# A change to a kernel

A Trainium2 kernel in raw Bass. Each change is traced through the code before it is run; then its result is given, and at the end why.

## The inputs

From the reference program:

~~~python
kernel_name = 'mk_gnn_resnorm_d4_gnn_r32_20a787'
~~~

The reference program's inputs, by name, type and shape:

~~~text
x: float32 [6250, 64]
src: int32 [100000]
dst: int32 [100000]
edge_attr_32: float32 [100000, 32]
edge_type_2: int32 [100000]
L0_gnn_relation_emb: float32 [2, 64]
L0_gnn_att_w: float32 [128, 1]
L0_gnn_att_b: float32 [1]
L0_gnn_W_w: float32 [64, 64]
L0_gnn_W_b: float32 [64]
L1_gnn_W_std: float32 [64, 64]
L1_gnn_a_src_std: float32 [64]
L1_gnn_a_dst_std: float32 [64]
L1_gnn_b_std: float32 [64]
L1_gnn_W_skip: float32 [128, 64]
L1_gnn_a_src_skip: float32 [64]
L1_gnn_a_dst_skip: float32 [64]
L1_gnn_b_skip: float32 [64]
L2_gnn_Wq: float32 [64, 64]
L2_gnn_bq: float32 [64]
L2_gnn_Wk: float32 [64, 64]
L2_gnn_bk: float32 [64]
L2_gnn_Wf: float32 [64, 64]
L2_gnn_bf: float32 [64]
L3_gnn_Wq: float32 [3, 64, 64]
L3_gnn_Wk: float32 [3, 64, 64]
L3_gnn_Wv: float32 [3, 64, 64]
L3_gnn_Wo: float32 [3, 64, 64]
L3_gnn_We: float32 [3, 32, 4]
L3_gnn_Wem: float32 [3, 160, 32]
L3_gnn_bem: float32 [3, 32]
L3_gnn_gn: float32 [3, 64]
L3_gnn_bn: float32 [3, 64]
L3_gnn_ge: float32 [3, 32]
L3_gnn_be: float32 [3, 32]
~~~

## The kernel

This version passes the check below. Parts that the changes do not touch are left out, as marked.

~~~python
from contextlib import ExitStack, contextmanager
import math
import numpy as np
import concourse.bass as bass
from concourse import mybir
F32 = mybir.dt.float32
I32 = mybir.dt.int32
BF16 = mybir.dt.bfloat16
F32R = mybir.dt.float32r
ALU = mybir.AluOpType
ACT = mybir.ActivationFunctionType
AX = mybir.AxisListType
P = 128
N, E, D, DE, NH = 6250, 100000, 64, 32, 4
C = -(-N // P)
NP = P * C
K = 28
CHUNKS = 28
KT = K * CHUNKS
# ... lines 20 to 22 left out
REP = 4
# ... lines 24 to 27 left out
class Link:
    def __init__(self, eng, sem, base=0):
        self.eng, self.sem, self.base, self.n = eng, sem, base, 0
    def __call__(self, ins):
        self.n += 1
        ins.then_inc(self.sem, 1)
        self.eng.wait_ge(self.sem, self.base + self.n)
# ... lines 35 to 71 left out
    def signals(self, names, pairs="", prefix=""):
# ... lines 73 to 75 left out
    def sbuf(self, name, shape, dtype=F32):
        return self.ctx.enter_context(scratch(self.nc, name, shape, dtype))
# ... lines 78 to 106 left out
def bc(ap, n):
    return ap.unsqueeze(len(ap.shape)).to_broadcast([*ap.shape, n])
def mid(ap, n):
    return ap.unsqueeze(1).to_broadcast([ap.shape[0], n, ap.shape[1]])
def flat(ap):
    return ap.rearrange("p a b -> p (a b)")
MASK_ROWS = 16
PE_COLS = 8
ADDED = K - PE_COLS
# ... lines 116 to 118 left out
COLUMN_RING = 2
NG = 7
KEY_W = KT // NG
# ... lines 122 to 132 left out
    return (work, later), (halves, dict(pairs=[P, 2, ADDED, P], hot_pe=[P, PE_COLS, P], heads=[P, 2, PE_COLS, D]))
# ... lines 134 to 137 left out
        halves, pairs = ph.shared("hots", *hots)
        later.update(pairs)
        later["b_rows"] = ph.sbuf("b_rows", [P, 2, K, D])[:]
        first, keys = ph.shared("keys", dict(turn=[P, KT], turned=[P, NG, P]), dict(keys=[P, K, P]))
# ... lines 142 to 144 left out
        later.update(sc_neg=ph.sbuf("sc_neg", [P, CHUNKS, PE_COLS])[:], sc_c=ph.sbuf("sc_c", [P, CHUNKS, PE_COLS])[:],
                     sc_s=ph.sbuf("sc_s", [P, CHUNKS, PE_COLS])[:], sc_rel=ph.sbuf("sc_rel", [P, CHUNKS, PE_COLS])[:])
        banks = ph.psum("banks", [P, 8, 512])[:]
        g.key = ph.sbuf("key", [P, KT])
        g.ones = ph.sbuf("ones", [P, P])
        g.before, g.after = ph.sbuf("before", [P, P]), ph.sbuf("after", [P, P])
        ph.now = ph.block(drained=False)
# ... lines 152 to 159 left out
    b_rows, turn, turned, sc_neg, sc_c, sc_s, sc_rel = (later[n] for n in "b_rows turn turned sc_neg sc_c sc_s sc_rel".split())
# ... lines 161 to 174 left out
    zeros = ph.sbuf("zeros", [P, 1568])
# ... lines 176 to 241 left out
        gp.iota(kpos, [[1, KT]], base=0, channel_multiplier=KT).then_inc(s["pool_link"], 1)
# ... lines 243 to 249 left out
        link = Link(v, s["dve_link"])
# ... lines 251 to 310 left out
        for part, ids in enumerate((hi_f, lo_f)):
# ... lines 312 to 397 left out
    KG = [(k, k + 4) for k in range(0, ADDED, 4)]
# ... lines 399 to 405 left out
    b_rows, pairs, earlier, sums, prod, keys = (tiles[n] for n in "b_rows pairs earlier sums prod keys".split())
    found_d, member_c, member_s, xa, hot_pe, heads = (
        tiles[n] for n in "found_d member_c member_s xa hot_pe heads".split())
    sc_neg, sc_c, sc_s, sc_rel = (tiles[n] for n in "sc_neg sc_c sc_s sc_rel".split())
    b_f = ph.sbuf("b_f", [P, 2, D, K])
# ... lines 411 to 419 left out
    dot = ph.sbuf("dot", [P, C])
    prime = ph.sbuf("prime", [1, 2 * REP])
    found = ph.sbuf("found", [P, PE_COLS])
# ... lines 423 to 436 left out
    LINKS = 11
# ... lines 438 to 582 left out
        def add_column(q0, i, end=False):
# ... lines 584 to 617 left out
        act.sem_inc(s["b_turned"], 1)
# ... lines 619 to 696 left out
        gp.wait_ge(s["x_spread"], 16 * C)
GC = C // NG
# ... lines 699 to 708 stand in the diff
SET = C // SETS
RING = 6
# ... lines 711 to 717 stand in the diff
    R = D + 2 * H
    TW = {"gat": D + 2, "dot": 2 * D, "multi": 2 * D + DE if update else 2 * D}[kind]
    BW = {"gat": 1, "dot": D, "multi": D + DE if update else D}[kind]
    EW = DE if kind == "multi" else 1
    tiles = dict(b_f=[P, 2, BW, K], values=[P, 2, R, K], state=[P, K, R], e_rows=[P, 2, K, EW],
# ... lines 723 to 731 stand in the diff
    return dict(rows=[P, 2, K, TW]), tiles
class Picks:
    def __init__(self, nc, g, ph, kind, ahead, cols=None):
# ... lines 735 to 741 stand in the diff
            self.hot = ph.sbuf("hot", [P, 2, X // 2, SETS, P], F32R)
            self.pair = ph.sbuf("pair", [P, 2, SETS, KF, SET], F32R)
        else:
            self.hot = ph.sbuf("hot", [P, 2, X, SETS, P], F32R)
            self.pair = g.pair
# ... lines 747 to 753 stand in the diff
    act.wait_ge(pk.s["keys_loaded"], 16 * n)
    for j in range(SETS):
        last = nc.scalar.activation(pk.hot[:, place, :, j, :], pk.keys[:], ACT.Abs,
                                    bias=g.row[:, j * SET:j * SET + 1], scale=-1.0)
    last.then_inc(pk.s["hot_link"], 1)
def one_hots_end(nc, act, pk, n, place):
    X = pk.X
    act.wait_ge(pk.s["hot_link"], n)
    for i0, i1 in ((0, X // 2), (X // 2, X)):
        part = pk.hot[:, place, i0:i1].rearrange("p x s e -> p (x s e)")
        last = nc.scalar.activation(part, part, ACT.Relu, bias=1.0, scale=-1.0)
    last.then_inc(pk.s["hot_made"], 1)
def half_hots(nc, g, act, pk, n, m, first=False):
    if not first:
        act.wait_ge(pk.s["cols_done"], pk.X * (n - 2) + 2 * (m + 1))
    act.wait_ge(pk.s["keys_loaded"], 16 * n)
    for j in range(SETS):
        last = nc.scalar.activation(pk.hot[:, m, :, j, :], pk.keys[:, 2 * m:2 * m + 2, :], ACT.Abs,
                                    bias=g.row[:, j * SET:j * SET + 1], scale=-1.0)
# ... lines 773 to 778 stand in the diff
    link(nc.vector.tensor_scalar(heads.bitcast(I32), part.bitcast(I32), HIGH, None, ALU.bitwise_and))
    nc.vector.tensor_copy(pk.pair[:, 0, j].rearrange("p w c -> p c w"), heads)
    nc.vector.tensor_tensor(pk.pair[:, 1, j].rearrange("p w c -> p c w"), part, heads,
                            ALU.subtract).then_inc(pk.s["pairs_made"], 1)
    v.wait_ge(pk.s["pairs_made"], j + 1)
# ... lines 784 to 786 left out
def edges(nc, g, ph, banks, rows, tiles, ready, kind, pk=None, a=None, update=False, clear=None, ahead=0, cols=None):
    H = NH if kind == "multi" else 1
    FZ = D + H
    R = FZ + H
# ... lines 791 to 795 left out
    BW = spread.shape[1]
    seed0 = D + 1 if kind == "gat" else 0
    states = g.d_e72 if kind == "multi" else g.d_e66
    multi = kind == "multi"
    EW = DE if multi else 1
    G4 = K // 4
    HALVES = ((0, 4), (4, G4))
    wide_rows = kind != "gat"
    MR = SPREAD_ROWS if wide_rows else 1
# ... lines 805 to 812 stand in the diff
        SCANS = [(f, min(f + FR, FZ), 0) for f in range(0, FZ, FR)]
    FA = SCANS[len(SCANS) // 2 - 1][1]
    X = pk.X if pk else 0
    EARLY = X // 2
    KG = K - X
    s = ph.signals("pool_steps sp_steps we_read state_init dve_link logits_done exps_done loaded e_turned e_copied "
# ... lines 819 to 833 stand in the diff
    given = ph.sbuf("given", [P, FZ])
    carry = ph.sbuf("carry", [P, D]) if kind != "gat" else None
# ... lines 836 to 839 left out
    stat = ph.sbuf("stat", [P, 2, K])
# ... lines 841 to 858 stand in the diff
    ps_eT, ps_em, ps_both, ps_same, ps_w, ps_keep = (
        banks[:, 0], banks[:, 1:3], banks[:, 1:4], banks[:, 5, 256:], banks[:, 5], banks[:, 6:8])
    if kind == "gat":
# ... lines 862 to 865 left out
    weights = ps_w[:, 0:H * K].rearrange("p (h k) -> p h k", k=K)
    keep_z = ps_w[:, H * K:2 * H * K].rearrange("p (h k) -> p h k", k=K)
# ... lines 868 to 876 stand in the diff
    block = ph.now
    def pairs(eng, body):
        with eng.Fori(0, LOOPS - 1 if X else LOOPS) as t:
            for b in range(2):
                body(t, b, True)
        if X:
            for b in range(2):
                body(LOOPS - 1, b, False)
    @block.sync
    def _(sp):
        if multi:
            sp.dma_start(w_cat[:], a["w_cat"]).then_inc(s["loaded"], 16)
            if not update:
# ... lines 890 to 896 stand in the diff
            sp.wait_ge(s["zeros_set"], 1)
        sp.wait_ge(ready["spread_done"], 16 * C)
        if update:
            sp.dma_start(em_rows[:, 0], edge_rows(g.d_em)[:, 0:K, :]).then_inc(s["em_loaded"][0], 16)
        for c in range(2):
            if c:
                sp.wait_ge(s["b_turned"], c)
            sp.dma_start(b_rows[:], edge_rows(spread)[:, c * K:c * K + K, :]).then_inc(s["b_loaded"], 16)
        def one(t, b, more):
            chunk = 2 * t + b
            cols = bass.ds(chunk * K, K)
            if multi:
# ... lines 909 to 911 left out
                sp.dma_start(e_rows[:, b], edge_rows(g.d_edge)[:, cols, :]).then_inc(s["e_loaded"][b], 16)
            sp.wait_ge(s["b_turned"], chunk + 2)
            sp.dma_start(b_rows[:], edge_rows_after(spread, 2 * K)[:, cols, :]).then_inc(s["b_loaded"], 16)
            if update:
                sp.sem_inc(s["sp_steps"], 1)
                sp.wait_ge(s["norm_filled"], chunk + 1)
# ... lines 918 to 924 stand in the diff
                    sp.wait_ge(picks["hot_made"], chunk + AH + 3)
                    sp.dma_start(keys, step_keys(g, X, chunk + AH + 4 + AT)).then_inc(picks["keys_loaded"], 16)
            if clear is not None:
                sp.dma_start(edge_rows(clear)[:, cols, :], mid(zeros[:], K)).then_inc(s["e_stored"][b], 16)
# ... lines 929 to 934 left out
        if update:
            sp.wait_ge(s["em_loaded"][0], 16 * (CHUNKS + 1))
# ... lines 937 to 940 left out
    def _(gp):
# ... lines 942 to 951 left out
        with gp.Fori(1 if X else 0, LOOPS) as t:
            for b in range(2):
                gather(t, b, KG)
        gp.wait_ge(ready["spread_done"], 16 * C)
# ... lines 956 to 978 stand in the diff
            act.wait_ge(s["em_copied"], chunk + 2)
            act.dma_start(edge_rows(g.d_em)[:, cols, :], em_out[:]).then_inc(s["em_stored"][0], 16)
        def turn_b(chunk, b):
# ... lines 982 to 988 stand in the diff
            if update:
# ... lines 990 to 995 stand in the diff
        for b in range(2):
# ... lines 997 to 1002 stand in the diff
            if dot and (more or b == 0):
                half_hots(nc, g, act, pk, chunk + 2, 1)
            if multi and not update:
                turn_e(chunk)
            if update:
# ... lines 1008 to 1010 left out
                nc.scalar.activation(sq[:], norm, ACT.Square).then_inc(s["squared"], 1)
# ... lines 1012 to 1015 left out
                act.dma_start(edge_rows(g.d_edge)[:, cols, :], e_rows[:, b]).then_inc(s["e_stored"][b], 16)
            if wide_rows:
                act.wait_ge(s["q_done"], chunk + 1)
# ... lines 1019 to 1025 stand in the diff
            if multi:
                nc.scalar.activation(keep_z[:, :, 1:], factors[:, 0, :, 1:], ACT.Exp)
            nc.scalar.activation(first_f[:], factors[:, 0, :, 0], ACT.Exp).then_inc(s["exps_done"], 1)
            for h in range(H):
                wide = nc.scalar.activation(keep[:, h * FR:(h + 1) * FR, 1:], mid(factors[:, 0, h, 1:], FR), ACT.Exp)
# ... lines 1031 to 1037 stand in the diff
            else:
                act.wait_ge(s["spread_done"], (PARTS + 1) * (chunk + 1) + 1)
            if update:
# ... lines 1041 to 1046 left out
            nc.scalar.copy(state[:, :, FA:], values[:, b, FA:, :].rearrange("p f k -> p k f")).then_inc(s["states_turned"], 1)
            act.wait_ge(s["states_turned"], chunk + 3)
# ... lines 1049 to 1054 stand in the diff
        act.wait_ge(s["stored"], 16 * (CHUNKS + 1))
        for b in range(2):
            if update:
                act.wait_ge(s["e_stored"][b], 16 * (LOOPS + 1))
        if multi:
            act.wait_ge(s["em_stored"][0], 16 * (CHUNKS + 1))
    @block.tensor
    def _(pe):
        def columns(n, place, first=False):
            pe.wait_ge(picks["hot_made"], n)
            for i in range(X):
# ... lines 1066 to 1070 left out
                for j in range(SETS):
                    for part in range(2):
                        mm = nc.tensor.matmul(ps_cols[i], hot[:, place, i, j, :], flat(g.pair[:, part, j]),
                                              start=(j, part) == (0, 0), stop=(j, part) == (SETS - 1, 1))
                mm.then_inc(picks["cols_done"], 1)
        def wide_columns(n, first=False):
            for i in range(X):
                pe.wait_ge(picks["hot_made"], 2 * (n - 1) + i // 2 + 1)
                if not first or i >= 2:
                    pe.wait_ge(picks["cols_taken"], X * (n - 1) + i - 1)
                for h in range(2):
                    for j in range(SETS):
                        for part in range(2):
                            mm = nc.tensor.matmul(ps_cols[i][:, h], hot[:, i // 2, i % 2, j, :],
# ... lines 1085 to 1091 stand in the diff
                for b in range(2):
                    wide_columns(2 * t + b + 2)
            wide_columns(CHUNKS)
            pe.wait_ge(picks["cols_taken"], X * CHUNKS)
        elif X:
            pe.wait_ge(picks["pairs_made"], SETS)
# ... lines 1098 to 1103 left out
        def join_tails():
            pe.wait_ge(s["tails_wide"], 1)
            if multi:
                pe.wait_ge(s["em_copied"], CHUNKS + 1)
            nc.tensor.transpose(ps_t[0:FZ, 0:P], g.tail[:, 0:FZ], g.ident[:])
            nc.tensor.transpose(ps_t[0:FZ, P:2 * P], wide[:], g.ident[:]).then_inc(s["tails_turned"], 1)
            pe.wait_ge(s["tails_joined"], 1)
            nc.tensor.transpose(ps_b[:, 0:FZ], sm[:, 0:P], g.ident[0:FZ, 0:FZ])
            nc.tensor.transpose(ps_b[:, FZ:2 * FZ], mx[:, 0:P], g.ident[0:FZ, 0:FZ]).then_inc(s["tails_given"], 1)
        if not multi:
            join_tails()
# ... lines 1115 to 1123 stand in the diff
                mm.then_inc(s["e_turned"], 1)
        def sums(chunk, b, round_):
            pe.wait_ge(s["em_copied"], chunk + 1)
# ... lines 1127 to 1131 left out
            for i, (q0, q1) in enumerate(HALVES):
                mm = nc.tensor.matmul(ps_em[:, i, 0:(q1 - q0) * P], g.ident[:], em_rows[:, 0, 4 * q0:4 * q1, :],
                                      start=False, stop=False)
            mm.then_inc(s["norm_filled"], 1)
            pe.wait_ge(s["gathered"][b], 16 * KG * (round_ + 1))
            for i, (q0, q1) in enumerate(HALVES):
# ... lines 1138 to 1143 stand in the diff
                if update:
                    sums(chunk, b, t)
                    pe.wait_ge(s["e_ready"][b], t + 1)
                else:
                    pe.wait_ge(s["e_loaded"][b], 16 * (t + 1))
                turn(chunk, b)
                pe.wait_ge(s["em_copied"], chunk + 1)
                for i, q0, q1 in THIRDS:
                    for q in range(q0, q1):
                        if q % 4 == 0:
                            pe.wait_ge(s["e_copied"], 2 * chunk + q // 4 + 1)
                        mm = nc.tensor.matmul(ps_both[:, i, (q - q0) * (16 + P):(q - q0 + 1) * (16 + P)], e_T[:, q, :], w_cat[:],
# ... lines 1156 to 1162 stand in the diff
            if i == 0:
                link(nc.vector.tensor_tensor(member[:], mid(g.iota[:, 0:SET], X),
                                             bc(g.in_set[:, n + AT - 1, PICKED - X:], SET), ALU.is_equal))
            v.wait_ge(picks["cols_done"], X * (n - 1) + i + 1)
            nc.vector.tensor_tensor(found.rearrange("p (h w) c -> p h w c", h=2),
                                    ps_cols[i].rearrange("p h (w c) -> p h w c", c=SET),
                                    member[:, i].unsqueeze(1).unsqueeze(1).to_broadcast([P, 2, HALF, SET]),
# ... lines 1170 to 1175 stand in the diff
                                             ALU.is_equal))
            for i in range(i0, i1):
                v.wait_ge(picks["cols_done"], X * (n - 1) + i + 1)
                nc.vector.tensor_tensor(found[:, i - i0], ps_cols[i].rearrange("p (w c) -> p w c", c=SET),
                                        mid(member[:, i], TW), ALU.mult).then_inc(picks["cols_taken"], 1)
            v.wait_ge(picks["cols_taken"], X * (n - 1) + i1)
# ... lines 1182 to 1185 left out
            v.sem_inc(s["rows_used"][b], 1)
        if dot:
# ... lines 1188 to 1194 stand in the diff
            nc.vector.memset(zeros[:], 0.0).then_inc(s["zeros_set"], 1)
        nc.vector.memset(maxima[:], -BIG)
        nc.vector.memset(values[:, 1], 0.0)
# ... lines 1198 to 1205 left out
        v.sem_inc(s["em_copied"], 1)
# ... lines 1207 to 1209 left out
        def spread_value(chunk, b, start, before):
            v.wait_ge(s["b_turned"], chunk + 1)
            first = b_f[:, b, :, 0]
# ... lines 1213 to 1215 left out
            part = flat(b_f[:, b])
# ... lines 1217 to 1226 left out
        def spread_q(b, i):
            for f0 in range(0, HEAD_ROWS, MR):
                last = nc.vector.tensor_tensor_scan(ps_q[:, f0 * K:(f0 + MR) * K], ps_same[:, 0:MR * K],
# ... lines 1230 to 1237 left out
        def first_em(chunk, b, before):
            v.wait_ge(s["b_turned"], chunk + 1)
            first = b_f[:, b, D:, 0]
            nc.vector.scalar_tensor_tensor(first, before, g.same[:, bass.ds(chunk * K, 1)], first,
                                           ALU.mult, ALU.add).then_inc(s["em_first"], 1)
        def spread_em(chunk, b):
            v.wait_ge(s["em_first"], chunk + 1)
            v.wait_ge(s["mask_ready"], chunk + 1)
            for f0 in range(D, BW, MR):
# ... lines 1247 to 1253 stand in the diff
                take(n, 0, at, 0, EARLY, link)
                take(n, 0, at, EARLY, X, link)
            take(AH + 1, 0, KG, 0, EARLY, link)
            v.wait_ge(ready["spread_done"], 16 * C)
            v.wait_ge(ready["seeded"], 16)
        if wide_rows:
            nc.vector.tensor_copy(carry[:], g.seed[:, 0:D]).then_inc(s["carried"], 1)
        else:
            spread_value(0, 0, 0, g.seed[:, seed0:seed0 + BW])
# ... lines 1263 to 1269 stand in the diff
            link = Link(v, s["dve_link"], chunk * LINKS)
            G, B, V = rows[:, b], b_f[:, b].rearrange("p f k -> p k f"), values[:, b]
# ... lines 1272 to 1280 left out
            v.wait_ge(s["gathered"][b], 16 * (KG * (t + 1) - (X * AH if X and b == 0 else 0)))
# ... lines 1282 to 1327 left out
            if multi:
                v.wait_ge(s["we_ready"], chunk + 1)
# ... lines 1330 to 1332 left out
            for h in range(H):
                last = nc.vector.tensor_tensor_scan(maxima[:, h, 1:], cut_c, logits[:, h], maxima[:, h, 0:1],
# ... lines 1335 to 1337 left out
            link(nc.vector.tensor_tensor(factors[:, 0], maxima[:, :, 0:K], mid(cut_c, H), ALU.add))
            nc.vector.tensor_tensor(factors[:, 0], factors[:, 0], maxima[:, :, 1:], ALU.subtract).then_inc(s["logits_done"], 1)
            v.wait_ge(s["logits_done"], chunk + 1)
# ... lines 1341 to 1347 stand in the diff
            nc.vector.tensor_tensor(V[:, 0:D, :].rearrange("p (h d) k -> p h d k", h=H),
                                    G[:, :, v0:v0 + D].rearrange("p k (h d) -> p h d k", h=H),
                                    weights.unsqueeze(2).to_broadcast([P, H, HF, K]),
# ... lines 1351 to 1356 stand in the diff
            nc.vector.tensor_tensor(given[:, 0:D].rearrange("p (h d) -> p h d", h=H),
                                    before[:, 0:D].rearrange("p (h d) -> p h d", h=H),
# ... lines 1359 to 1366 left out
            for f0, f1, m in SCANS:
                last = nc.vector.tensor_tensor_scan(flat(V[:, f0:f1, :]), flat(keep[:, m:m + f1 - f0, :]),
                                                    flat(V[:, f0:f1, :]), 0.0, ALU.mult, ALU.add)
                if f1 == FA:
                    last.then_inc(s["states_half"], 1)
            last.then_inc(s["states_done"], 1)
            v.wait_ge(s["states_done"], chunk + 1)
# ... lines 1374 to 1380 stand in the diff
        nc.vector.memset(mx[:, 0:1], -BIG)
        nc.vector.memset(sm[:, 0:1], 0.0)
        nc.vector.tensor_copy(g.tail[:, 0:R], values[:, 1, :, K - 1])
        widen_maxima(nc, wide, values[:, 1, FZ:R, K - 1], D, H).then_inc(s["tails_wide"], 1)
        link = Link(v, s["join_link"])
# ... lines 1386 to 1397 left out
PART_BUFS = 2
TURNS = ((0, 4), (4, GC))
assert C == NG * GC and GC <= 8
def node_tiles(kind, width=D, extra=False, w_o=None, out_w=0, out=None, lent=False, **_):
    R = D + 2 * (NH if kind == "multi" else 1)
    summing = kind == "sum"
    tiles = dict(agg=[P, C, D], part=[P, PART_BUFS if summing else 1, 2, REP, GC * D if summing else 1],
                 st=[P, C, 1 if summing else R], own=[P, 1 if summing else GC, D], tmp=[P, GC, D + 2])
    if lent:
        tiles.update(tmp=[P, GC, KF], out=[P, C, out_w - KF], kf=[P, KF_RING, GC, KF])
# ... lines 1408 to 1413 left out
def nodes(nc, g, ph, banks, turned, tiles, kind, rows=None, bias=None, gelu=False, renew=False, w_o=None, h_norm=None, copy=None,
# ... lines 1415 to 1417 left out
    H = NH if kind == "multi" else 1
    FZ = D + H
    R = FZ + H
    states = g.d_e72 if kind == "multi" else g.d_e66
    gat, multi, summing = kind == "gat", kind == "multi", kind == "sum"
# ... lines 1423 to 1447 left out
    part, st, own, heads = (tiles[n] for n in "part st own tmp".split())
# ... lines 1449 to 1453 left out
    both = ph.sbuf("both", [P, FZ])
    merged = ph.sbuf("merged", [P, R])
    bias_sb = ph.sbuf("bias", [P, D])
    gs = ph.sbuf("gs", [P, 2, D])
# ... lines 1458 to 1521 left out
    def _(v):
        link = Link(v, s["dve_link"])
# ... lines 1524 to 1583 left out
        def normalise(j, n=0):
# ... lines 1585 to 1606 left out
            last = nc.vector.tensor_tensor(target, target, bc(stat[:, 1], D), ALU.mult)
            if multi and n == 0:
                link(last)
                link(nc.vector.tensor_tensor(target, target, mid(gs[:, 0], GC), ALU.mult))
                last = nc.vector.tensor_tensor(target, target, mid(gs[:, 1], GC), ALU.add)
# ... lines 1612 to 1615 left out
        def split(j):
            v.wait_ge(s["result_copied"], NB * (j + 1))
            part = kf[:, j % KF_RING] if lent else g.proj[:, slice(*groups[j]), :]
            split_set(nc, g, v, pk, j, heads, part)
        late = 1 if norm else 0
        finish(0)
        for j in range(NG):
            if mix and j + 1 < NG:
                finish(j + 1)
            if norm:
                for n in range(norms):
# ... lines 1627 to 1633 stand in the diff
                split(j)
    def turned_rows(step, j):
        return (agg, agg_T, D) if step == "mix" else (rows, rows_T, width)
    @block.scalar
    def _(act):
        if not summing:
# ... lines 1640 to 1645 stand in the diff
                return
            one_hots(nc, g, act, pk, 1, 1, True)
# ... lines 1648 to 1650 left out
        def functions(j):
            cols = slice(*groups[j])
            if gat:
                act.wait_ge(s["shifted"], j + 1)
                nc.scalar.activation(flat(share[:]), flat(share[:]), ACT.Exp).then_inc(s["exp_done"], 1)
# ... lines 1656 to 1661 left out
        def copy_turned(step, j):
            _, turned_T, w = turned_rows(step, j)
# ... lines 1664 to 1760 left out
    return dict(s, copied=NB * NG)
def layer(nc, g, node, edge=None):
    with phase(nc) as ph:
        turned, rows = ph.shared("turned", *[f for f, _ in (node_tiles(**node), edge_tiles(**edge) if edge else ({}, {}))])
# ... lines 1765 to 1771 stand in the diff
class Graph:
    pass
def build(nc, a, out):
    g = Graph()
    with ExitStack() as ctx:
# ... lines 1777 to 1782 left out
        g.ident, g.iota = sb("ident", [P, P]), sb("iota", [P, P])
        g.pcol = sb("pcol", [P, 1])
        g.row = sb("row", [P, C])
        g.same, g.cut = sb("same", [P, KT + 2 * K]), sb("cut", [P, KT])
        g.src = sb("src", [P, KT + 2 * K], I32)
        g.in_set = sb("in_set", [P, STEPS, PICKED])
# ... lines 1789 to 1792 left out
        g.seed, g.tail = sb("seed", [P, 96]), sb("tail", [P, 72])
# ... lines 1794 to 1800 left out
        g.d_q64, g.d_q96 = dram("d_q64", [NP, 64]), dram("d_q96", [NP, 96])
# ... lines 1802 to 1806 left out
        def w_edges(i):
            return {k: a[k][i] for k in ("w_cat", "e_norm")}
        with scratch(nc, "proj", [P, C, D + 2]) as proj:
          g.proj = proj
          with scratch(nc, "pair", [P, 2, SETS, D + 2, SET], F32R) as pair:
            g.pair = pair
            gat = dict(out=proj, out_w=D + 2, from_sbuf=True, tables=[(g.d_t66, 0, D + 2)],
# ... lines 1814 to 1818 left out
            layer(nc, g, dict(kind="gat", rows=g.xh, bias=a["b_std"], gelu=True, width=2 * D,
                              **dict(gat, weights=g.gat_w[:, 0, :])), dict(kind="gat", clear=g.d_b96, ahead=2))
# ... lines 1821 to 1829 stand in the diff
                              spread=(g.d_b96, 160, 256), seed=(g.d_q96, 96)),
                  dict(kind="multi", a=w_edges(i + 1), update=True))
        layer(nc, g, dict(kind="multi", w_o=a["w_o"][2], h_norm=a["h_norm"][2], store=out))
# ... lines 1833 to 1861 left out
    l3_w0 = np.zeros((D + 1, 192), f)
# ... lines 1863 to 1894 left out
~~~

## The check

Each version is built for the chip and then run in the instruction-level simulator with its race detector on. The run must end, and the outputs must be finite and agree with the reference within bounds. A version can fail by a data race, a semaphore race, a deadlock, NaN or inf, wrong values, a read of memory that it has not written, or a refusal by the build. The simulator fills memory that was never written with NaN and refuses most reads of bytes that still belong to an earlier tile.

## Change 1, to the kernel above

~~~diff
--- before.py
+++ after.py
@@ -699,10 +699,12 @@
 GROUPS = [(j * GC, (j + 1) * GC) for j in range(NG)]
 COLS = {"gat": 8, "dot": 4}
 FIRST_COLS = 7
+MULTI_COLS = 3
 PICKED = max(COLS.values())
 HALF = D
 KF = 2 * D
 KF_RING = 3
+HOT_RING = 2
 AHEAD = 2
 STEPS = AHEAD + CHUNKS
 SETS = 7
@@ -711,7 +713,7 @@
 KEYS = (STEPS + 1) * PICKED
 KEY_TURNS = [(r, min(r + P, KEYS)) for r in range(0, KEYS, P)]
 assert SETS * SET == C
-def edge_tiles(kind, update=False, clear=None, **_):
+def edge_tiles(kind, update=False, clear=None, cols=None, **_):
     X = COLS.get(kind, 0)
     multi_kind = kind == "multi"
     H = NH if multi_kind else 1
@@ -723,9 +725,12 @@
                  e_T=[P, K // 4 if kind == "multi" else 1, P], sq=[P, K, EW],
                  zeros=[P, 96])
     tiles.update(mx=[D + H, P + 1], sm=[D + H, P + 1], fac=[D + H, 2, P])
-    if kind == "multi":
+    if cols and multi_kind:
+        del tiles["sq"], tiles["zeros"]
+        tiles.update(em_out=[P, K, EW], prod=[P, K, D])
+    elif kind == "multi":
         tiles.update(em_rows=[P, 1, K, EW], em_out=[P, K, EW])
-    if kind != "dot":
+    if kind != "dot" and not (cols and multi_kind):
         tiles.update(b_rows=[P, K, BW], prod=[P, K, D if multi_kind else 1])
     if kind == "gat":
         tiles.update(found=[P, X // 2, TW, SET])
@@ -735,7 +740,14 @@
         X = self.X = cols or COLS[kind]
         self.ahead, self.first = ahead, AHEAD - ahead
         self.wide = kind == "dot"
+        self.ring = kind == "multi"
         self.s = ph.signals("hot_link hot_made keys_loaded cols_done cols_taken pair_link pairs_made", prefix="pick_")
+        if self.ring:
+            self.keys = g.h[:, K:K + 2 * X, :].rearrange("p (x a) e -> p x a e", a=2)
+            self.member = g.h[:, K + 2 * X:K + 3 * X, 0:SET]
+            self.hot = ph.sbuf("hot", [P, HOT_RING, SETS, P], F32R)
+            self.pair = ph.sbuf("pair", [P, 2, SETS, KF, SET], F32R)
+            return
         self.keys = ph.sbuf("keys", [P, X, P])
         self.member = ph.sbuf("member", [P, X, SET])
         if self.wide:
@@ -747,7 +759,10 @@
 def step_keys(g, X, step):
     return g.d_key[bass.ds(((step - 1) * PICKED + PICKED - X) * P, X * P)].partition_broadcast(P)
 def load_first_keys(nc, g, sp, pk):
-    sp.dma_start(pk.keys[:], step_keys(g, pk.X, pk.first + 1)).then_inc(pk.s["keys_loaded"], 16)
+    keys = step_keys(g, pk.X, pk.first + 1)
+    if pk.ring:
+        keys = keys.rearrange("p (x a e) -> p x a e", a=2, e=P // 2)
+    sp.dma_start(pk.keys[:], keys).then_inc(pk.s["keys_loaded"], 16)
 def one_hots(nc, g, act, pk, n, place, first=False):
     if not first:
         act.wait_ge(pk.s["cols_done"], pk.X * (n - 2))
@@ -773,6 +788,18 @@
     last.then_inc(pk.s["hot_link"], 1)
     act.wait_ge(pk.s["hot_link"], 2 * (n - 1) + m + 1)
     part = pk.hot[:, m].rearrange("p x s e -> p (x s e)")
+    nc.scalar.activation(part, part, ACT.Relu, bias=1.0, scale=-1.0).then_inc(pk.s["hot_made"], 1)
+def column_hot(nc, g, act, pk, n, i, slot, first=False):
+    q = pk.X * (n - 1) + i
+    if not first:
+        act.wait_ge(pk.s["cols_done"], 2 * (q - 1))
+    act.wait_ge(pk.s["keys_loaded"], 16 * n)
+    for j in range(SETS):
+        last = nc.scalar.activation(pk.hot[:, slot, j, :].rearrange("p (a e) -> p a e", a=2), pk.keys[:, i], ACT.Abs,
+                                    bias=g.row[:, j * SET:j * SET + 1], scale=-1.0)
+    last.then_inc(pk.s["hot_link"], 1)
+    act.wait_ge(pk.s["hot_link"], q + 1)
+    part = pk.hot[:, slot].rearrange("p s e -> p (s e)")
     nc.scalar.activation(part, part, ACT.Relu, bias=1.0, scale=-1.0).then_inc(pk.s["hot_made"], 1)
 def split_set(nc, g, v, pk, j, heads, part):
     link = Link(v, pk.s["pair_link"], j)
@@ -805,8 +832,9 @@
     PARTS = 1
     HEAD_ROWS = D // NH
     HF = D // H
+    ring = multi and pk is not None
     if multi:
-        FR = HF // 2
+        FR = HF // 4 if ring else HF // 2
         SCANS = [(h * HF + f, h * HF + f + FR, h * FR) for h in range(H) for f in range(0, HF, FR)]
     else:
         FR = FZ // 2 + 1 if wide_rows else FZ // 4 + 1
@@ -819,15 +847,19 @@
                    "we_product we_ready em_copied norm_filled pre_ready gelu_done centred squared var_ready rooted tail_saved "
                    "b_loaded b_turned spread_done mask_ready q_first q_done carried em_first em_spread factors_wide states_done states_turned zeros_set "
                    "states_half tails_wide tails_turned join_link tails_shifted tails_exp tails_joined tails_given stored "
-                   "first_link",
+                   "first_link h_kept",
                    "idx_ready e_loaded gathered rows_used e_ready e_stored em_loaded em_stored", "edge_")
     rows = rows["rows"]
-    b_f, values, state, e_rows, e_T, sq, zeros = (tiles[n] for n in "b_f values state e_rows e_T sq zeros".split())
+    b_f, values, state, e_rows, e_T = (tiles[n] for n in "b_f values state e_rows e_T".split())
+    sq, zeros = (None, None) if ring else (tiles["sq"], tiles["zeros"])
     dot = kind == "dot"
     if dot:
         b_rows = g.h[:, 0:K, :]
         lent = views(flat(g.proj[:]), dict(prod=[P, K, D], found=[P, KF, SET]))
         prod, found = lent["prod"], lent["found"]
+    elif ring:
+        b_rows, prod = g.h[:, 0:K, :], tiles["prod"]
+        found = flat(prod)[:, 0:HALF * SET].rearrange("p (w c) -> p w c", c=SET)
     else:
         b_rows, prod = tiles["b_rows"], tiles["prod"]
     idx = ph.sbuf("idx", [P, 2, K], I32)
@@ -841,18 +873,20 @@
     if multi:
         w_cat = ph.sbuf("w_cat", [P, 16 + P])
         we_rows = ph.sbuf("we_rows", [P, K, NH])
-        gs = ph.sbuf("gs", [P, 2, DE])
+        gs = ph.sbuf("gs", [P, 2, DE]) if update else None
     prime = ph.sbuf("prime", [1, 5])
     wide = ph.sbuf("tail_maxima", [P, FZ])
     mx, sm, fac = (tiles[n] for n in "mx sm fac".split())
     if X:
         picks, keys, hot, member = pk.s, pk.keys[:], pk.hot, pk.member
-        if not dot:
+        if kind == "gat":
             found = tiles["found"]
         HB = 2 if dot else 1
         AH, AT = pk.ahead, pk.first
         if dot:
             ps_cols = [banks[:, 2 * (i % 2):2 * (i % 2) + 2, 0:SET * HALF] for i in range(X)]
+        elif ring:
+            ps_half = [banks[:, i, 0:SET * HALF] for i in (3, 7)]
         else:
             bank_of = [i if i < RING else i - RING // 2 - 1 for i in range(X)]
             ps_cols = [banks[:, i, 0:SET * TW] for i in bank_of]
@@ -868,9 +902,13 @@
     keep = flat(ps_keep)[:, 0:(H * FR if multi else FR) * K].rearrange("p (f k) -> p f k", k=K)
     ps_t, ps_b = banks[:, 3, 0:2 * P], banks[:, 3, 2 * P:2 * P + 2 * FZ]
     THIRDS = [(i, q, min(q + 3, G4)) for i, q in enumerate(range(0, G4, 3))]
+    PARTS_E = [(q, min(q + 3, G4)) for q in range(0, G4, 3)] if ring else HALVES
+    NE = len(PARTS_E)
+    ps_logits = banks[:, 0, 3 * P:3 * P + 16 * G4]
     def product(i, q0, q1):
         return ps_both[:, i, 0:(q1 - q0) * (16 + P)].rearrange("p (q x) -> p q x", x=16 + P)
-    em_rows, em_out = (tiles[n] for n in ("em_rows", "em_out")) if multi else (None, None)
+    em_rows = tiles["em_rows"] if multi and not ring else None
+    em_out = tiles["em_out"] if multi else None
     norm = ps_em.rearrange("p a x -> p (a x)")[:, 0:K * DE].rearrange("p (k f) -> p k f", f=DE)
     def e_columns(b, q):
         return e_rows[:, b, 4 * q:4 * q + 4, :].rearrange("p k f -> p (k f)")
@@ -890,7 +928,11 @@
                 sp.dma_start(g.d_em[EP:EP + K, :], g.d_edge[0:K, :]).then_inc(s["em_stored"][1], 16)
             if update:
                 sp.dma_start(gs[:], a["e_norm"].partition_broadcast(P)).then_inc(s["loaded"], 16)
-        for n in range(2, 2 if not X else 3 if dot else AH + 4):
+        if ring:
+            sp.wait_ge(picks["hot_made"], X)
+            sp.dma_start(keys, step_keys(g, X, 2 + AT).rearrange("p (x a e) -> p x a e", a=2, e=P // 2)
+                         ).then_inc(picks["keys_loaded"], 16)
+        for n in range(2, 2 if not X or ring else 3 if dot else AH + 4):
             sp.wait_ge(picks["hot_made"], HB * (n - 1))
             sp.dma_start(keys, step_keys(g, X, n + AT)).then_inc(picks["keys_loaded"], 16)
         if clear is not None:
@@ -918,7 +960,11 @@
                 sp.dma_start(em_rows[:, 0], edge_rows_after(g.d_em, K)[:, cols, :]).then_inc(s["em_loaded"][0], 16)
             if X and more:
                 sp.sem_inc(s["sp_steps"], 1)
-                if dot:
+                if ring:
+                    sp.wait_ge(picks["hot_made"], X * (chunk + 2))
+                    sp.dma_start(keys, step_keys(g, X, chunk + 3 + AT).rearrange("p (x a e) -> p x a e", a=2, e=P // 2)
+                                 ).then_inc(picks["keys_loaded"], 16)
+                elif dot:
                     sp.wait_ge(picks["hot_made"], 2 * (chunk + 2))
                     sp.dma_start(keys, step_keys(g, X, chunk + 3 + AT)).then_inc(picks["keys_loaded"], 16)
                 else:
@@ -956,23 +1002,33 @@
         gp.wait_ge(ready["seeded"], 16)
         gp.wait_ge(s["gathered"][0], 16 * (KG * LOOPS - (X * AH if X else 0)))
         gp.wait_ge(s["gathered"][1], 16 * KG * LOOPS)
+        if ring:
+            gp.wait_ge(s["b_turned"], CHUNKS + 2)
+            gp.wait_ge(picks["cols_taken"], 2 * X * CHUNKS)
+            nc.gpsimd.tensor_copy(g.h, g.x).then_inc(s["h_kept"], 1)
+            gp.wait_ge(s["h_kept"], 1)
     @block.scalar
     def _(act):
         def turn_e(n):
-            for half, (q0, q1) in enumerate(HALVES):
-                act.wait_ge(s["e_turned"], 2 * n + half + 1)
+            for part, (q0, q1) in enumerate(PARTS_E):
+                act.wait_ge(s["e_turned"], NE * n + part + 1)
                 nc.scalar.copy(flat(e_T[:, q0:q1, :]), ps_eT[:, 0:(q1 - q0) * P]).then_inc(s["e_copied"], 1)
         def widen_mask(start):
             nc.scalar.copy(same_w[:, :, 1:], mid(g.same[:, bass.ds(start + 1, K - 1)], MR)).then_inc(s["mask_ready"], 1)
         def copy_logits(chunk):
             act.wait_ge(s["we_product"], chunk + 1)
+            if ring:
+                nc.scalar.copy(flat(we_rows[:]), ps_logits).then_inc(s["we_ready"], 1)
+                return
             for i, q0, q1 in THIRDS:
                 cp = nc.scalar.copy(we_rows[:, 4 * q0:4 * q1, :].rearrange("p (q k) h -> p q (k h)", k=4),
                                     product(i, q0, q1)[:, :, 0:16])
             cp.then_inc(s["we_ready"], 1)
         def save_product(chunk, cols):
             act.wait_ge(s["em_stored"][0], 16 * (chunk + 1))
-            for i, q0, q1 in THIRDS:
+            for i, (q0, q1) in enumerate(HALVES if ring else ()):
+                cp = nc.scalar.copy(flat(em_out[:, 4 * q0:4 * q1, :]), ps_em[:, i, 0:(q1 - q0) * P])
+            for i, q0, q1 in THIRDS if not ring else ():
                 cp = nc.scalar.copy(em_out[:, 4 * q0:4 * q1, :].rearrange("p (q k) f -> p q k f", k=4),
                                     product(i, q0, q1)[:, :, 16:].rearrange("p q (k f) -> p q k f", k=4))
             cp.then_inc(s["em_copied"], 1)
@@ -982,7 +1038,7 @@
             act.wait_ge(s["b_loaded"], 16 * (chunk + 1))
             nc.scalar.copy(b_f[:, b], b_rows[:].rearrange("p k f -> p f k")).then_inc(s["b_turned"], 1)
         act.dma_start(prime[0:1, 0:1], g.d_x[0:1, 0:1]).then_inc(s["stored"], 16)
-        for n in range(2, AH + 3 if X and not dot else 2):
+        for n in range(2, AH + 3 if X and kind == "gat" else 2):
             one_hots(nc, g, act, pk, n, n % 2, n == 2)
             one_hots_end(nc, act, pk, n, n % 2)
         for b in range(2):
@@ -990,6 +1046,8 @@
                 act.dma_start(prime[0:1, 2 + b:3 + b], g.d_x[0:1, 0:1]).then_inc(s["e_stored"][b], 16)
         if multi:
             act.dma_start(prime[0:1, 4:5], g.d_x[0:1, 0:1]).then_inc(s["em_stored"][0], 16)
+        for i in range(HOT_RING, X if ring else 0):
+            column_hot(nc, g, act, pk, 1, i, i % HOT_RING)
         act.wait_ge(s["state_init"], 1)
         if wide_rows:
             widen_mask(0)
@@ -997,6 +1055,9 @@
             turn_b(b, b)
         if dot:
             half_hots(nc, g, act, pk, 2, 0)
+        if ring:
+            for i in range(HOT_RING):
+                column_hot(nc, g, act, pk, 2, i, (X + i) % HOT_RING)
         def one(t, b, more):
             chunk = 2 * t + b
             cols = bass.ds(chunk * K, K)
@@ -1019,7 +1080,7 @@
                 widen_mask((chunk + 1) * K)
             if multi:
                 copy_logits(chunk)
-            if X and not dot and more:
+            if kind == "gat" and more:
                 one_hots(nc, g, act, pk, chunk + AH + 3, (b + AH + 1) % 2)
             act.wait_ge(s["logits_done"], chunk + 1)
             nc.scalar.activation(weights, factors[:, 1], ACT.Exp)
@@ -1031,7 +1092,10 @@
             wide.then_inc(s["factors_wide"], 1)
             if multi:
                 save_product(chunk, cols)
-            if X and not dot and more:
+            if ring and (more or b == 0):
+                for i in range(HOT_RING, X):
+                    column_hot(nc, g, act, pk, chunk + 2, i, (X * (b + 1) + i) % HOT_RING)
+            if kind == "gat" and more:
                 one_hots_end(nc, act, pk, chunk + AH + 3, (b + AH + 1) % 2)
             if wide_rows:
                 act.wait_ge(s["q_done"], chunk + 1)
@@ -1049,6 +1113,9 @@
             act.dma_start(edge_rows(states)[:, cols, :], state[:]).then_inc(s["stored"], 16)
             if dot and more:
                 half_hots(nc, g, act, pk, chunk + 3, 0)
+            if ring and more:
+                for i in range(HOT_RING):
+                    column_hot(nc, g, act, pk, chunk + 3, i, (X * (b + 2) + i) % HOT_RING)
         pairs(act, one)
         act.wait_ge(s["tails_shifted"], 1)
         nc.scalar.activation(flat(fac[:]), flat(fac[:]), ACT.Exp).then_inc(s["tails_exp"], 1)
@@ -1085,7 +1152,23 @@
                                                   flat(pk.pair[:, part, j, h * HALF:(h + 1) * HALF, :]),
                                                   start=(j, part) == (0, 0), stop=(j, part) == (SETS - 1, 1))
                 mm.then_inc(picks["cols_done"], 1)
-        if dot:
+        def ring_columns(n, b, first=False):
+            for i in range(X):
+                q = X * (n - 1) + i
+                pe.wait_ge(picks["hot_made"], q + 1)
+                for h in range(2):
+                    if not first or i:
+                        pe.wait_ge(picks["cols_taken"], 2 * (q - 1) + h + 1)
+                    for j in range(SETS):
+                        for part in range(2):
+                            mm = nc.tensor.matmul(ps_half[h], hot[:, (X * b + i) % HOT_RING, j, :],
+                                                  flat(pk.pair[:, part, j, h * HALF:(h + 1) * HALF, :]),
+                                                  start=(j, part) == (0, 0), stop=(j, part) == (SETS - 1, 1))
+                    mm.then_inc(picks["cols_done"], 1)
+        if ring:
+            pe.wait_ge(picks["pairs_made"], SETS)
+            ring_columns(1, 0, True)
+        elif dot:
             pe.wait_ge(picks["pairs_made"], SETS)
             wide_columns(1, True)
             with pe.Fori(0, LOOPS - 1) as t:
@@ -1115,9 +1198,9 @@
             return
         pe.wait_ge(s["loaded"], 16 * (2 if update else 1))
         def turn(n, b):
-            for half, (q0, q1) in enumerate(HALVES):
-                if half:
-                    pe.wait_ge(s["e_copied"], 2 * n + 1)
+            for part, (q0, q1) in enumerate(PARTS_E):
+                if part:
+                    pe.wait_ge(s["e_copied"], NE * n + part)
                 for q in range(q0, q1):
                     mm = nc.tensor.transpose(ps_eT[:, (q - q0) * P:(q - q0 + 1) * P],
                                              e_columns(b, q), g.ident[:])
@@ -1138,6 +1221,27 @@
                 mm = nc.tensor.matmul(ps_em[:, i, 0:(q1 - q0) * P], g.ident[:], rows[:, b, 4 * q0:4 * q1, 0:DE],
                                       start=False, stop=True)
             mm.then_inc(s["pre_ready"], 1)
+        def with_picks(t, b, more):
+            chunk = 2 * t + b
+            pe.wait_ge(s["e_loaded"][b], 16 * (t + 1))
+            turn(chunk, b)
+            pe.wait_ge(s["em_copied"], chunk + 1)
+            for i, (q0, q1) in enumerate(HALVES):
+                for q in range(q0, q1):
+                    if q % 3 == 0:
+                        pe.wait_ge(s["e_copied"], NE * chunk + q // 3 + 1)
+                    nc.tensor.matmul(ps_em[:, i, (q - q0) * P:(q - q0 + 1) * P], e_T[:, q, :], w_cat[:, 16:],
+                                     start=True, stop=True)
+                    mm = nc.tensor.matmul(ps_logits[:, 16 * q:16 * q + 16], e_T[:, q, :], w_cat[:, 0:16],
+                                          start=True, stop=True)
+            mm.then_inc(s["we_product"], 1)
+            if more or b == 0:
+                ring_columns(chunk + 2, b + 1)
+        if ring:
+            pairs(pe, with_picks)
+            pe.wait_ge(picks["cols_taken"], 2 * X * CHUNKS)
+            join_tails()
+            return
         with pe.Fori(0, LOOPS) as t:
             for b in range(2):
                 chunk = 2 * t + b
@@ -1156,7 +1260,7 @@
                                               start=True, stop=True)
                 mm.then_inc(s["we_product"], 1)
         join_tails()
-    LINKS = {"gat": 6, "dot": 12, "multi": 17 if update else 11}[kind] + (1 + X if dot else 3 if X else 0)
+    LINKS = {"gat": 6, "dot": 12, "multi": 17 if update else 11}[kind] + (1 + X if dot else 1 + 2 * X if ring else 3 if X else 0)
     @block.vector
     def _(v):
         def wide_take(n, buf, i, link):
@@ -1170,6 +1274,17 @@
                                     ALU.mult).then_inc(picks["cols_taken"], 1)
             v.wait_ge(picks["cols_taken"], X * (n - 1) + i + 1)
             link(nc.vector.tensor_reduce(rows[:, buf, KG + i, :], found, AX.X, ALU.add))
+        def ring_take(n, buf, i, link):
+            q = X * (n - 1) + i
+            if i == 0:
+                link(nc.vector.tensor_tensor(member, mid(g.iota[:, 0:SET], X),
+                                             bc(g.in_set[:, n + AT - 1, PICKED - X:], SET), ALU.is_equal))
+            for h in range(2):
+                v.wait_ge(picks["cols_done"], 2 * q + h + 1)
+                nc.vector.tensor_tensor(found, ps_half[h].rearrange("p (w c) -> p w c", c=SET),
+                                        mid(member[:, i], HALF), ALU.mult).then_inc(picks["cols_taken"], 1)
+                v.wait_ge(picks["cols_taken"], 2 * q + h + 1)
+                link(nc.vector.tensor_reduce(rows[:, buf, KG + i, h * HALF:(h + 1) * HALF], found, AX.X, ALU.add))
         def take(n, buf, at, i0, i1, link):
             if i0 == 0:
                 link(nc.vector.tensor_tensor(member[:], mid(g.iota[:, 0:SET], X), bc(g.in_set[:, n + AT - 1, PICKED - X:], SET),
@@ -1188,7 +1303,11 @@
             link = Link(v, s["first_link"])
             for i in range(X):
                 wide_take(1, 0, i, link)
-        if not X or dot:
+        if ring:
+            link = Link(v, s["first_link"])
+            for i in range(X):
+                ring_take(1, 0, i, link)
+        if not X or dot or ring:
             v.wait_ge(ready["spread_done"], 16 * C)
             v.wait_ge(ready["seeded"], 16)
         if clear is not None:
@@ -1247,7 +1366,7 @@
                 part = flat(b_f[:, b, f0:f0 + MR, :])
                 last = nc.vector.tensor_tensor_scan(part, ps_same[:, 0:MR * K], part, 0.0, ALU.mult, ALU.add)
             last.then_inc(s["em_spread"], 1)
-        if X and not dot:
+        if kind == "gat":
             link = Link(v, s["first_link"])
             for n in range(1, AH + 1):
                 at = KG - X * (AH + 1 - n)
@@ -1263,7 +1382,7 @@
         if update:
             first_em(0, 0, g.seed[:, D:BW])
             spread_em(0, 0)
-        if X and not dot:
+        if kind == "gat":
             take(AH + 1, 0, KG, EARLY, X, link)
         def one(t, b, more):
             chunk = 2 * t + b
@@ -1341,7 +1460,9 @@
             v.wait_ge(s["states_turned"], chunk + 1)
             nc.vector.tensor_copy(V[:, FZ:R, :], maxima[:, :, 1:])
             nc.vector.tensor_copy(maxima[:, :, 0:1], maxima[:, :, K:K + 1])
-            if X and not dot and (more or b == 0):
+            if ring and (more or b == 0):
+                ring_take(chunk + 2, 1 - b, 0, link)
+            if kind == "gat" and (more or b == 0):
                 take(chunk + AH + 2, 1 - b, KG, 0, EARLY, link)
             v.wait_ge(s["exps_done"], chunk + 1)
             nc.vector.tensor_copy(V[:, D:FZ, :], weights)
@@ -1351,6 +1472,8 @@
                                     ALU.mult).then_inc(s["rows_used"][b], 1)
             if dot and (more or b == 0):
                 wide_take(chunk + 2, 1 - b, 1, link)
+            if ring and (more or b == 0):
+                ring_take(chunk + 2, 1 - b, 1, link)
             if update:
                 spread_em(chunk + 1, 1 - b)
             before = values[:, 1 - b, 0:FZ, K - 1]
@@ -1374,7 +1497,10 @@
             if dot and (more or b == 0):
                 wide_take(chunk + 2, 1 - b, 2, link)
                 wide_take(chunk + 2, 1 - b, 3, link)
-            elif X and (more or b == 0):
+            elif ring and (more or b == 0):
+                for i in range(2, X):
+                    ring_take(chunk + 2, 1 - b, i, link)
+            elif kind == "gat" and (more or b == 0):
                 take(chunk + AH + 2, 1 - b, KG, EARLY, X, link)
             assert link.n == LINKS or not more, (kind, update, link.n)
         pairs(v, one)
@@ -1627,7 +1753,7 @@
                     normalise(j, n)
             if not mix and j + 1 < NG:
                 finish(j + 1)
-            if pk is not None and gat and j >= late:
+            if pk is not None and not summing and j >= late:
                 split(j - late)
         if pk is not None:
             for j in range(0 if summing else NG - late, NG):
@@ -1640,6 +1766,10 @@
             act.wait_ge(s["scanned"], 1)
             nc.scalar.activation(flat(fac2[:]), flat(fac2[:]), ACT.Exp).then_inc(s["tails_exp"], 1)
         def first_hots():
+            if pk.ring:
+                for i in range(HOT_RING):
+                    column_hot(nc, g, act, pk, 1, i, i, True)
+                return
             if pk.wide:
                 for m in range(2):
                     half_hots(nc, g, act, pk, 1, m, True)
@@ -1765,7 +1895,8 @@
         wide, chunk = ph.shared("wide", *[f for _, f in (node_tiles(**node), edge_tiles(**edge) if edge else ({}, {}))])
         banks = ph.psum("banks", [P, 8, 512])[:]
         ph.now = ph.block()
-        pk = Picks(nc, g, ph, edge["kind"], edge["ahead"], edge.get("cols")) if edge and edge["kind"] in COLS else None
+        pk = Picks(nc, g, ph, edge["kind"], edge["ahead"], edge.get("cols")
+                   ) if edge and (edge["kind"] in COLS or "cols" in edge) else None
         ready = nodes(nc, g, ph, banks, turned, wide, pk=pk, **node)
         if edge:
             edges(nc, g, ph, banks, rows, chunk, ready, pk=pk, **edge)
@@ -1821,9 +1952,9 @@
           layer(nc, g, dict(kind="gat", rows=g.x, bias=a["b_skip"], renew=True, lent=True, weights=a["l2_w"], extra=True,
                             out_w=3 * D, tables=[(g.d_t128, 0, 2 * D), (g.d_q64, 2 * D, 3 * D)],
                             spread=(g.d_b64, 2 * D, 3 * D), seed=(g.d_q64, D)), dict(kind="dot", a=a, ahead=0))
-        layer(nc, g, dict(kind="dot", rows=g.x, copy=g.h, weights=a["l3_w0"], extra=True, out_w=192,
+        layer(nc, g, dict(kind="dot", rows=g.x, lent=True, weights=a["l3_w0"], extra=True, out_w=192,
                           tables=[(g.d_t128, 0, 128), (g.d_q64, 128, 192)], spread=(g.d_b64, 128, 192),
-                          seed=(g.d_q64, D)), dict(kind="multi", a=w_edges(0)))
+                          seed=(g.d_q64, D)), dict(kind="multi", a=w_edges(0), ahead=0, cols=MULTI_COLS))
         with nc.Fori(0, 2) as i:
             layer(nc, g, dict(kind="multi", rows=g.h, w_o=a["w_o"][i], h_norm=a["h_norm"][i], weights=a["l3_w"][i + 1],
                               extra=True, out_w=256, tables=[(g.d_t160, 0, 160), (g.d_q96, 160, 256)],
~~~

### Trace

1. Hunks in order.
- Constants: MULTI_COLS=3, HOT_RING=2.
- edge_tiles with cols: drops sq, zeros, em_rows and b_rows; keeps em_out and prod.
- Picks.ring: keys and member become views of g.h; hot is [P,2,SETS,P], pair is its own buffer.
- load_first_keys reshapes the source; column_hot is new (hot_link, hot_made, cols_done).
- edges: FR=HF//4, h_kept, b_rows in g.h, found in prod, gs only with update, ps_half in banks 3 and 7, PARTS_E, ps_logits at the end of bank 0.
- SP: key loads per step. Pool: final copy g.x to g.h.
- ACT: turn_e in three parts, copy_logits and save_product from new places, column_hot calls.
- PE: ring_columns, turn by PARTS_E, with_picks.
- DVE: ring_take, LINKS, narrowed gat conditions.
- nodes/layer/build: split for any non-summing kind, ring first_hots, lent dot node without copy=g.h, cols=3.

2. Sizes. C=49, SETS=7, SET=7, HALF=64, KF=128. `ps_half` holds 448 floats, inside one bank. `keep` has H*FR=4*4=16 rows of 28, 448 floats, so it ends inside bank 6 and bank 7 is free for ps_half[1]. `found` needs 448 of prod's 1792 floats. Bank 3 was the last bank of ps_both, which the ring path no longer writes.

3. Do the hot slots agree? ACT, n=1: q=0,1 go to slots 0,1; i=2 goes to slot 0 after cols_done>=2, meaning column 0 with both halves. n=2: q=3 takes slot (3+0)%2=1 after cols_done>=4, and q=4 takes slot 0 after 6. At chunk 0, i=2 is q=5, slot (3+2)%2=1; then n=3 gives q=6,7 in slots 0,1. At chunk 1, q=8 has slot 0 and q=9,10 have slots 1,0. PE uses (X*b+i)%2 with b+1: chunk 0 gives q=3,4,5 in 1,0,1; chunk 1 gives 6,7,8 in 0,1,0. Each further pair of chunks adds 6, so parity holds up to the last columns.

4. Can keys be replaced too early? SP loads step 2 after hot_made>=3, and step chunk+3 after `hot_made` >= 3*(chunk+2). Every Abs of the earlier step precedes its Relu behind `hot_link`. The last load is at chunk 25, for n=28, which is read at chunk 26. No load is left over for the final Pool copy to overtake.

5. Deadlock? PE at chunk c, column 0 of n=c+2, needs hots made in the previous trip and cols_taken for the column before. DVE takes column 0 before exps_done, column 1 after rows_used, column 2 late. ACT's i=2 hot waits for cols_done of column 0 only, and its n=c+3 hots for columns 1 and 2. Column 2 half h needs the take of column 1 half h, which DVE reaches without needing the later ACT hots. At chunk 0 the prologue supplies q=3,4. At chunk 27 neither side runs columns. No cycle appears.

6. Link counts: ring_take gives one link for member and two per column, 1+2*3=7, matching `1 + 2 * X` on top of 11. The assertion holds so far as the printed lines show.

7. Does the Pool copy overwrite live bytes of g.h? It waits for b_turned>=30 (all 30 b_rows loads read) and cols_taken>=168 (all key and member reads finished). `h_kept` then closes it before the next layer. During the node part the rows are g.x.

8. Bank 0 is newly shared. ps_eT takes columns 0..383 and `ps_logits = banks[:, 0, 3 * P:3 * P + 16 * G4]` columns 384..495. The bytes are disjoint, but the bank and all four quadrants are the same. Who touches it at chunk 0? PE: transposes 0..2, e_turned=1; waits e_copied>=1; transposes 3..5, e_turned=2; waits e_copied>=2; transpose 6, e_turned=3. ACT then runs `nc.scalar.copy(flat(e_T[:, 6:7, :]), ps_eT[:, 0:P])`, a read of bank 0, which raises e_copied to 3.

9. What holds PE's next write away from that read? `em_copied` >= 1 is met by DVE's initial increment. For q=0, `pe.wait_ge(s["e_copied"], NE * chunk + q // 3 + 1)` asks for 1, already met. PE writes ps_em in bank 1, then the q=0 logits into bank 0. q=1 and q=2 have no wait; q=3 asks for 2, already met. Only q=6 asks for 3. So six logits matmuls write bank 0 with nothing ordering them against ACT's third copy. In the middle, chunk 10, the values are 31, 32 and 33, with the same gap; at chunk 27 they are 82, 83 and 84, with the same gap.

10. Could another wait close it? em_copied>=chunk+1 comes from the previous chunk's save_product, before this turn_e. No wait on e_copied 3n+3 stands ahead of q=6. The Trainium skill's PSUM page says a TensorE write and a ScalarE read in one bank and quadrant collide even at disjoint columns, and must be guarded by bank. The earlier layout wrote products to banks 1..3, so transposes in bank 0 never met this.

11. Later bank 0 pairs: copy_logits(chunk) reads it while PE might start turn(chunk+1). ACT does that copy before the i=2 column_hot, and ring_columns(chunk+2) waits for that hot_made, so this pair is ordered. At the last trips, chunk 26 still runs columns and 27 has no successor. In banks 3 and 7 PE waits for cols_taken by half. In banks 1 and 2 em_copied protects the save_product read. Only the pair of step 9 stays open.

12. Space: what a partition holds in all cannot be totalled from the printed lines. The lent node's unseen lines are not guessed at.

13. Weighing: slot and link handling close. The open fault is PE's logits writes for q=0..5 against ACT's copy of the third transposed part in bank 0, met in the first chunk of the first multi layer, with the two accesses beginning right after transpose 6. The forecast is a PSUM bank conflict, reported as a data race. The remaining doubt is whether the detector treats disjoint columns of one bank as a conflict.

Verdict before the run: it fails with a data race (chance of passing: 22 in 100).

### Result

The version failed with a data race.

~~~text
PsumBankConflict: PSUM bank conflict (core 0): Activation READ(banks_13170) and the earlier PE WRITE(banks_13170) both use PSUM bank 0, partitions 0-31, and nothing orders them: the earlier instruction is PE instruction #24954 and engine Activation is only synchronized with PE instructions through #24946.
Prior Instruction I-15005 :  PE Matmult out=[dt.float32@banks_13170_set+432:[[4096, 128], [1, 16]]] in=[dt.float32@w_cat_14079_set:[[144, 128], [1, 16]], dt.float32@wide_13169_set+11808:[[15522, 128], [1, 128]]] start_tensor_calc=True stop_tensor_calc=True tile_size=(128, 128) tile_position=(0, 0) 
Current Instruction I-14573 : ACT TensorCopy wait:S[edge_e_turned]>=R[Activation_tmp_14570] out=[dt.float32@wide_13169_set+12192:[[15522, 128], [1, 128]]] in=[dt.float32@banks_13170_set:[[4096, 128], [1, 128]]]  update:S[edge_e_copied]++1
~~~

## Trying a fix

Steps 8 to 10 found it: the PE write at `banks` +432 is `ps_logits` for q=3 (384+48), PE #24954, eight instructions after transpose 6 (#24946). `q % 3 == 0` asks for the third `e_copied` only at q=6. All three copies must precede the first logits write in bank 0.

~~~diff
--- before.py
+++ after.py
@@ -1229,6 +1229,6 @@
             for i, (q0, q1) in enumerate(HALVES):
                 for q in range(q0, q1):
-                    if q % 3 == 0:
-                        pe.wait_ge(s["e_copied"], NE * chunk + q // 3 + 1)
+                    if q == 0:
+                        pe.wait_ge(s["e_copied"], NE * (chunk + 1))
                     nc.tensor.matmul(ps_em[:, i, (q - q0) * P:(q - q0 + 1) * P], e_T[:, q, :], w_cat[:, 16:],
                                      start=True, stop=True)
~~~

At q=0 PE now waits for NE * (chunk + 1), so every ACT read of `ps_eT` precedes every logits write. The last copy needs only `e_turned` of the transposes already issued, so no cycle arises. The count matches three increments per chunk, and no space changes. `copy_logits` is still ordered before the next `turn` through the last column's `hot_made`. The remaining risk is a later fault in unprinted lines that this race hid. Chance of passing: 79 in 100.

The patched version passed the check.

The run confirms the ordering fault and its cure; the patched version was not run on a chip. PE waits for all three copies of a chunk before its first logits write to bank 0. What it gives up is overlap: the `ps_em` products of q=0 to 5, in banks 1 and 2, can no longer start before the third copy is done, though they need only the `e_T` parts that they read. Layout and ring stay.

## Why change 1 failed

The message and the Trainium skill's PSUM page give the rule: two engines in one bank and quadrant collide even at disjoint columns. In the starting kernel the products went to banks 1 to 3, so in the multi edge phase the printed lines put only the e transposes in bank 0. On a chip (not run), overlap would raise error 1004 and could corrupt the e_T copy.

The trace in hindsight. The forecast was right. Steps 8 and 9 decided it: the shared bank 0, then the waits that ask for only 1 and 2 while the third copy is still open. One slip: step 4 says the key load for n=28 "is read at chunk 26", but `column_hot(nc, g, act, pk, chunk + 3, ...)` reads it for columns 0 and 1 at chunk 25 too, and only i=2 falls at chunk 26; its conclusion stands. Step 12 rested on left-out lines; the build did go through. The message settles step 13's doubt: disjoint columns of one bank are reported as a conflict. The patched version keeps the slots, key loads, links and g.h copy of steps 3 to 7.

To carry over. When a matmul output moves into the spare columns of a PSUM bank that another engine also accesses, check that every write is ordered, before or after, against each of that engine's accesses to the bank in the same quadrants, whichever columns they touch. A wait before a later write does not order the writes issued ahead of it.
